# A change to a kernel

A Trainium2 kernel in raw Bass. Each change is traced through the code before it is run; then its result is given, and at the end why.

## The kernel

This version passes the check below. Parts that the changes do not touch are left out, as marked.

~~~python
from contextlib import ExitStack
import numpy as np
import concourse.bass as bass
from concourse import mybir
F32 = mybir.dt.float32
F32R = mybir.dt.float32r
BF16 = mybir.dt.bfloat16
I32 = mybir.dt.int32
U32 = mybir.dt.uint32
ALU = mybir.AluOpType
ACT = mybir.ActivationFunctionType
AX = mybir.AxisListType
P = 128
BATCH, SEQ, D = 2, 1024, 256
T = BATCH * SEQ
NT = T // P
DC = D // P
NG = 4
GT = NT // NG
EPS = 1e-5
STATES, RANK = 16, 128
E0, E1 = 8, 60
# ... lines 23 to 27 left out
K1 = 4
# ... lines 29 to 36 left out
HEADS, QK = 16, 64
class Route:
    def __init__(self, tiles_n, slots, result, etab_dram, w13_dram, w2_dram, routed, n_weights):
        self.tiles_n, self.routed, self.n_weights = tiles_n, routed, n_weights
        self.slots, self.result, self.etab_dram = slots, result, etab_dram
        self.w13_dram, self.w2_dram = w13_dram, w2_dram
        self.zero_dmas = -(-routed * P // ZERO_ROWS)
# ... lines 44 to 50 left out
def build(nc, x_in, a_log, d_param, xproj, dtproj, dt_bias, w13_0, w2_0,
          router1, w13_1, w2_1, shared13, shared2, wqk, wv_pairs, wo_h, gate_logit, rope, out):
    ctx = ExitStack()
    with ctx:
        def sb(name, shape, dt=F32):
            return ctx.enter_context(nc.sbuf_tensor(name, shape, dt))
        def sem(name):
            return ctx.enter_context(nc.semaphore(name))
        def dram(name, shape, dt=F32):
            return nc.dram_tensor(name, shape, dt).ap()
        ps = ctx.enter_context(nc.psum_tensor("ps", [P, 8, 512], F32))
# ... lines 62 to 69 left out
        xn = sb("xn", [P, NT, D])
        ident = sb("ident", [P, P])
        ident_b = sb("ident_b", [P, P], BF16)
        before = sb("before", [P, P], BF16)
        ones_b = sb("ones_b", [P, P], BF16)
        zero_b = sb("zero_b", [P, P], BF16)
        iota_e = sb("iota_e", [P, E1])
        iota_p = sb("iota_p", [P, 1])
        neg_half = sb("neg_half", [P, NT])
# ... lines 79 to 81 left out
        stat = sb("stat", [P, 2, NT])
        base0 = ExitStack()
        def sb0(name, shape, dt=F32):
            return base0.enter_context(nc.sbuf_tensor(name, shape, dt))
# ... lines 86 to 170 left out
        R0 = Route(TILES0, sorted0, result0, etab0, w13_0, w2_0, TILES0, E0)
# ... lines 172 to 181 left out
        ring_buffers(R0, 0, lambda name, shape, dt=F32: shared_memory[name] if name in shared_memory else sb0(name, shape, dt))
        base0.close()
        def sbk(name, shape, dt=F32):
            return ctx1.enter_context(nc.sbuf_tensor(name, shape, dt))
        ctx1 = ExitStack()
        xnr = sbk("xnr", [P, DC, T], F32R)
        xnl = sbk("xnl", [P, DC, T], F32R)
# ... lines 189 to 191 left out
        negmax = sbk("negmax", [P, 2, 8])
# ... lines 193 to 200 stand in the diff
        def sba(name, shape, dt=F32):
            return att.enter_context(nc.sbuf_tensor(name, shape, dt))
        slot_w = sbk("slot1", [P, K1, NT], U32)
        weight_w = sbk("weight1", [P, NT, 8])
# ... lines 205 to 213 stand in the diff
        wr = sba("wr", [P, 2, 2, DC, P], F32R)
# ... lines 215 to 221 left out
        rope_t = sba("rope_t", [P, 2, SEQ])
# ... lines 223 to 229 left out
        over = ExitStack()
# ... lines 231 to 236 stand in the diff
        route_buffers(R1, 1, E1, K1, lambda n, sh, dt=F32: route_early[n] if n in route_early else sbo(n, sh, dt), E1 + 1,
                            lambda n, sh, dt=F32: kept[n], E1 + 1)
        iota_b = sbo("iota_b", [P, E1], BF16)
        idx_b = sbo("idx_b", [P, K1, NT], BF16)
        neg_top = sbo("neg_top", [P, NT])
        soft = sbo("soft", [P, E1])
# ... lines 243 to 245 left out
        def sbm(name, shape, dt=F32):
            return over3.enter_context(nc.sbuf_tensor(name, shape, dt))
        ring_buffers(R1, 1, lambda n, sh, dt=F32: early[n] if n in early else sbm(n, sh, dt))
# ... lines 249 to 263 left out
        s_var = sem("variance_ready")
        s_rstd = sem("rstd_ready")
        s_xn = sem("xn_ready")
# ... lines 267 to 295 left out
        s_par1 = sem("params1_loaded")
        s_gate = sem("gate_step")
        s_gact = sem("gate_exp")
        s_xnT1_ps = sem("xn1T_in_psum")
        s_xnT1 = sem("xn1T_copied")
        s_split = sem("xn1_split")
        s_wraw = sem("head_weights_loaded")
        s_wsc = sem("head_weights_scaled")
        s_ws = sem("head_weights_split")
# ... lines 305 to 321 left out
        s_a7 = sem("bank7_swapped")
        s_e7 = sem("bank7_taken")
        s_t2 = sem("rotated")
        s_cols = sem("slot_columns_copied")
        s_staged = sem("token_tile_staged")
        s_rot = sem("rotation_added")
        s_qr = sem("qk_rounded")
        s_ql = sem("qk_split")
# ... lines 330 to 332 left out
        s_w1a = sem("weights1_exp")
        s_xnr = sem("xn1_rounded")
        s_logit = sem("logits1_copied")
        s_top = sem("top_differences_ready")
        s_rank = sem("ranks1_taken")
        s_kept = sem("scan_mask_made")
        R1.shared_added = sem('shared_added')
# ... lines 340 to 350 left out
        def w(eng, s, value):
            if not isinstance(value, int) or value > 0:
                eng.wait_ge(s, value)
        PAIRS = STATES // 2
        def state_pairs(eng, body, after_first=lambda b: None):
# ... lines 356 to 362 left out
            def step(ins):
                n[0] += 1
                ins.then_inc(r.step, 1)
                v.wait_ge(r.step, n[0])
# ... lines 367 to 409 left out
        def route_pe(pe, r):
            pe.wait_ge(r.m_ready, 1)
            half = r.E // 2
            for c in range(2):
                o = ps[:, 4 + c, 0:half * NT]
                mm = r.m[:, c * half:(c + 1) * half].rearrange("p e i -> p (e i)")
                cx = r.cumx[:, c * half:(c + 1) * half].rearrange("p e i -> p (e i)")
                pe.matmul(o, before[:], mm, start=True, stop=False)
                pe.matmul(o, ones_b[:], cx, start=False, stop=True)
            pe.matmul(ps[:, 6, 0:r.E], ones_b[:], r.cum[:, :, NT - 1], start=True, stop=True).then_inc(r.ranks_ready, 1)
# ... lines 420 to 439 left out
        def tile_steps(eng, r, fn, near_end=None):
# ... lines 441 to 563 left out
        def gather_pool(g, r, tiles):
            if tiles[0] == 0:
                for q in range(RING):
                    g.wait_ge(r.stored[q], 16 * r.routed // RING + r.stored_before)
            for i in tiles:
                for k in range(r.K):
                    n = i * r.K + k
                    if n >= 4:
                        g.wait_ge(r.added, n - 3)
                    g.indirect_dma_start(r.got[:, n % 4, :], None, r.result[:, :],
                                         bass.IndirectOffsetOnAxis(ap=r.slot[:, k, i:i + 1], axis=0)).then_inc(r.gathered[n % 4], 16)
# ... lines 575 to 596 left out
            def first():
                g.wait_ge(s_shw, 32)
# ... lines 599 to 649 left out
        def shared_dve(v):
            done = [0]
# ... lines 652 to 689 left out
        PAIRS_H = HEADS // 2
# ... lines 691 to 704 left out
        def piece_fill(pair, hh, p):
            return second_fill(pair, p) if hh else first_fill(pair, (Q0, K0, Q1, K1_)[p])
# ... lines 707 to 710 left out
        def heads_loop(eng, body):
            def four(hp, ends):
# ... lines 713 to 732 stand in the diff
            for c in range(DC):
                last = three(pe, ps[:, bank, :], wr[:, slot, which, c], wl[:, slot, which, c], xnr[:, c, sl], xnl[:, c, sl], c == 0, c == DC - 1)
            last.then_inc(s_b7, 1)
        def att_pe(pe):
# ... lines 737 to 769 left out
            def output(it, g, hh):
# ... lines 771 to 773 left out
                for j in range(2 * g + 2):
                    c0 = P if j == 2 * g + 1 else 0
                    last = pe.matmul(ps[:, 6, c0:2 * P], v[:, j, hd], pt[g % 2][:, j, c0:2 * P], start=j == 0, stop=j == 2 * g + 1)
                last.then_inc(s_b6, 1)
            def project_out(it, g, slot):
                pe.wait_ge(s_e6, project_fill(it, g) - 1)
                for a in range(2):
# ... lines 781 to 806 stand in the diff
                            if p == 0 and next_b == 0:
                                pe.wait_ge(s_ws, 2 * hp + c // 3 * 2 + (1 - hh) + 1)
                            piece(p, next_b, 1 - hh, piece_fill(pair, hh, p))
                        if g >= 0:
                            output(it, g, hh)
                        elif not first(it):
                            if hh == 1:
                                pe.wait_ge(s_e7, value_fill(pair, 3))
# ... lines 815 to 831 left out
        def swap(act, n, p, fill, bank=7):
            act.wait_ge(s_b7, fill)
# ... lines 834 to 839 stand in the diff
                    act.wait_ge(s_T, CHUNKS * it + ci + 1)
# ... lines 841 to 843 left out
                    cols = slice((qt % 2) * P, (qt % 2 + 1) * P)
                    act.copy(pt[g % 2][:, j0:j1, cols], ps[:, 4 + ci % 2, 0:(j1 - j0) * P].rearrange("p (j q) -> p j q", q=P)).then_inc(s_pl, 1)
# ... lines 846 to 856 left out
            def rounded(n, p, buf):
                act.wait_ge(s_rot, n + 1)
                act.copy(qkr[:, buf, p % 2, (p // 2) * 512:(p // 2 + 1) * 512], t1[:, p % 2, :]).then_inc(s_qr, 1)
            def output(it, g):
                act.wait_ge(s_b6, output_fill(it, g))
                act.copy(otr[:], ps[:, 6, 0:2 * P]).then_inc(s_otr, 1)
            def softmax_sums(i):
# ... lines 864 to 883 stand in the diff
                def take_output(qt):
                    if qt > 0:
                        output(it, qt // 2 - 1)
                    elif not first(it):
                        output(it - 1, 3)
                for qt in range(8):
                    probs(it, qt)
                    if qt % 2 == 0:
# ... lines 892 to 898 left out
                        if not last:
                            swap(act, n0 + p, p, piece_fill(pair, hh, p))
# ... lines 901 to 904 left out
                        if qt != 2:
# ... lines 906 to 991 stand in the diff
            v.wait_ge(s_w1, 1)
            v.reciprocal(R1.weight[:, :, K1:6], R1.weight[:, :, K1:6]).then_inc(s_w1, 1)
            v.wait_ge(s_w1, 2)
            v.tensor_tensor(R1.weight[:, :, 0:K1], R1.weight[:, :, 0:K1], R1.weight[:, :, 5:6].to_broadcast([P, NT, K1]), ALU.mult).then_inc(s_w1, 1)
            v.wait_ge(s_w1, 3)
        def split_qk(v, h, slot):
            v.wait_ge(s_wraw, (h + 1) * 16)
            for part in range(2):
                sl = slice(part * QK, (part + 1) * QK)
# ... lines 1001 to 1005 left out
            v.tensor_tensor(wl[:, slot], wraw[:], wr[:, slot].bitcast(F32), ALU.subtract).then_inc(s_ws, 1)
        def split_values(v, hp):
# ... lines 1008 to 1010 left out
            v.tensor_tensor(wvl[:], wvraw[:], wvr[:].bitcast(F32), ALU.subtract).then_inc(s_wvs, 1)
        def split_wo(v, h, slot):
            v.wait_ge(s_wor, (h + 1) * 16)
# ... lines 1014 to 1019 stand in the diff
                cols = (qn + 1) * P
# ... lines 1021 to 1023 left out
                dve.tensor_tensor(diagonal, diagonal, mask[:], ALU.add).then_inc(s_masked, 1)
# ... lines 1025 to 1027 left out
            def rest(n, p, buf):
                dve.wait_ge(s_qr, n + 1)
                o = (slice(None), buf, p % 2, slice((p // 2) * 512, (p // 2 + 1) * 512))
                dve.tensor_tensor(qkl[o], t1[:, p % 2, :], qkr[o].bitcast(F32), ALU.subtract).then_inc(s_ql, 1)
            def turned(n, p, bank=7):
                dve.wait_ge(s_a7, n + 1)
                w(dve, s_ql, n - 1)
                dve.tensor_tensor(t1[:, p % 2, :], ps[:, bank, :], rope_t[:, 0, (p // 2) * 512:(p // 2 + 1) * 512], ALU.mult).then_inc(s_e7, 1)
# ... lines 1036 to 1041 left out
            def add_out(it, g, b_out, par):
                dve.wait_ge(s_b6, project_fill(it, g))
                for a in range(2):
                    qn = 2 * g + a
                    i = b_out * 8 + qn
                    last = dve.scalar_tensor_tensor(xr[:, i, :], ps[:, 6, a * D:(a + 1) * D], rinv[:, par, qn:qn + 1], xr[:, i, :], ALU.mult, ALU.add)
                last.then_inc(s_e6, 1)
            def invert(it, g, par):
# ... lines 1050 to 1070 stand in the diff
                it, pair = 4 * hp + c, 2 * hp + c // 2
                b, hh = c // 2, c % 2
                prev_b = ((c + 3) % 4) // 2
                n0 = 4 * (it + 1)
                for qt in range(8):
# ... lines 1076 to 1089 left out
                    else:
# ... lines 1091 to 1093 left out
                            add_out(it, qt // 2 - 1, b, hh)
                        elif not first(it):
# ... lines 1096 to 1107 stand in the diff
                    if qt == 1 and c == 3 and not last_pair(hp):
                        dve.wait_ge(s_b7, first_fill(pair, V67))
                        split_qk(dve, 2 * hp + 3, 1)
                    if qt == 3 and c == 3 and not last_pair(hp):
# ... lines 1112 to 1116 left out
                    if qt == 3 and c == 0 and not first(it):
                        dve.wait_ge(s_b6, project_fill(it - 1, 3))
                        split_wo(dve, 2 * hp + 1, 1)
# ... lines 1120 to 1126 stand in the diff
                g.tensor_tensor(sw[64:128, p % 2, :], sw[64:128, p % 2, :], rope_t[64:128, 1, (p // 2) * 512:(p // 2 + 1) * 512], ALU.mult).then_inc(s_t2, 1)
# ... lines 1128 to 1135 stand in the diff
                g.tensor_copy(slot_cols[:].unsqueeze(2), R1.slot[:, 2 * part:2 * part + 2, bass.ds(tile, 1)]).then_inc(s_cols, 1)
                if part == 0:
                    g.tensor_copy(staged[:], xn[:, bass.ds(tile, 1), :].rearrange("p o d -> p (o d)")).then_inc(s_staged, 1)
                    g.wait_ge(s_staged, tile + 1)
                g.wait_ge(s_cols, 3 * before + 2)
                g.tensor_tensor(fence[:], iota_p[:], iota_p[:], ALU.add).then_inc(s_cols, 1)
                for k in range(2):
                    g.indirect_dma_start(R1.slots, bass.IndirectOffsetOnAxis(ap=slot_cols[:, k:k + 1], axis=0),
                                         staged[:], None).then_inc(R1.scattered, 16)
                g.wait_ge(R1.scattered, 32 * before + 32)
# ... lines 1146 to 1163 stand in the diff
        def att_sp(sp):
            def load_qk(h):
                w(sp, s_ws, h)
# ... lines 1167 to 1234 left out
        def _(g):
            n = [0]
            def step(ins):
                n[0] += 1
                ins.then_inc(s_const, 1)
                g.wait_ge(s_const, n[0])
# ... lines 1241 to 1259 left out
            def weigh(b, j):
                for q in range(2):
                    it = 2 * j + q
                    g.wait_ge(s_crow[q], 16 * (j + 1))
                    for c in range(DC):
                        g.wait_ge(s_scan, 2 * it + c + 1)
                        w(g, s_ysum, 2 * it + c - 3)
                        g.tensor_tensor(hc[:, q, c], state[:, q, c], crow[:, q], ALU.mult).then_inc(s_hc, 1)
# ... lines 1268 to 1287 stand in the diff
        N_CONST = 10
        @block.vector
        def _(v):
            def ln(layer):
                def statistics(q):
                    sl = slice(q * GT, (q + 1) * GT)
                    n = 2 * (layer * NG + q)
                    if layer == 0:
                        v.wait_ge(s_x[q], 16)
                    else:
                        gather_dve(v, R0, range(q * GT, (q + 1) * GT))
                        v.wait_ge(R0.added, GT * (q + 1))
                    for i in range(q * GT, (q + 1) * GT):
                        last = v.bn_stats(bn[:, i, :], xr[:, i, :])
                    last.then_inc(s_ln, 1)
                    v.wait_ge(s_ln, n + 1)
                    for i in range(q * GT, (q + 1) * GT):
                        last = v.bn_aggr(mean_var[:, i, :], bn[:, i, :])
                    last.then_inc(s_ln, 1)
                    v.wait_ge(s_ln, n + 2)
                    v.tensor_scalar(stat[:, 0, sl], mean_var[:, sl, 1], EPS, None, ALU.add).then_inc(s_var, 1)
                def normalise(q):
                    v.wait_ge(s_rstd, layer * NG + q + 1)
# ... lines 1311 to 1323 stand in the diff
                v.wait_ge(s_xb, q + 1)
                v.tensor_copy(bcT[:, q * 512:(q + 1) * 512], ps[0:BCR, 6 + q % 2, :]).then_inc(s_bcc, 1)
            v.wait_ge(R0.logits_ready, 1)
# ... lines 1327 to 1398 left out
            def gstep(ins):
                gs[0] += 1
                ins.then_inc(s_gate, 1)
                v.wait_ge(s_gate, gs[0])
            v.wait_ge(s_gact, 1)
            gstep(v.tensor_scalar(gsc[:], gsc[:], 1.0, None, ALU.add))
            gstep(v.reciprocal(gsc[:], gsc[:]))
            gstep(v.tensor_scalar(gsc[:, 1, :], gsc[:, 1, :], -1.0, 1.0, ALU.mult, ALU.add))
            gstep(v.tensor_scalar(gsc[:], gsc[:], QK ** -0.5, None, ALU.mult))
# ... lines 1408 to 1413 stand in the diff
            ln(1)
            att_dve(v)
            v.wait_ge(s_e6, ALL_OUTPUTS)
            v.wait_ge(s_e7, ALL_BANK7)
# ... lines 1418 to 1420 left out
        def _(act):
# ... lines 1422 to 1458 left out
            def terms(b, j):
                for q in range(2):
# ... lines 1461 to 1470 left out
                    for c in range(DC):
                        w(act, s_scan, 2 * it + c - 3)
                        act.activation(decay[:, q, c], delta[:, c, b * SEQ:(b + 1) * SEQ], ACT.Exp,
                                       scale=aneg[:, c, bass.ds(n, 1)]).then_inc(s_dec, 1)
            state_pairs(act, terms)
            experts_act(act, R0)
# ... lines 1477 to 1498 stand in the diff
        @block.tensor
        def _(pe):
            pe.wait_ge(s_const, N_CONST)
            for q in range(NG + 1):
                if q < NG:
                    pe.wait_ge(s_xn, q + 1)
# ... lines 1505 to 1597 left out
            for i in range(NT // 2):
                if i >= 2:
                    pe.wait_ge(s_yadd, i - 1)
                for a in range(2):
                    for c in range(DC):
                        tt = 2 * i + a
# ... lines 1604 to 1634 stand in the diff
                shared_gate_up(pe, 0)
            experts_pe(pe, R1, first_shared)
            shared_pe(pe)
def layouts(v):
# ... lines 1639 to 1653 left out
    half = QK // 2
# ... lines 1655 to 1681 left out
~~~

## The check

Each version is built for the chip and then run in the instruction-level simulator with its race detector on. The run must end, and the outputs must be finite and agree with the reference within bounds. A version can fail by a data race, a semaphore race, a deadlock, NaN or inf, wrong values, a read of memory that it has not written, or a refusal by the build. The simulator fills memory that was never written with NaN and refuses most reads of bytes that still belong to an earlier tile.

## Change 1, to the kernel above

~~~diff
--- before.py
+++ after.py
@@ -193,8 +193,12 @@
         rw1 = sbk("rw1", [P, DC, E1 + 1])
         t1 = sbk("t1", [P, 2, 512])
         until_table = ExitStack()
-        route_early = {n: until_table.enter_context(nc.sbuf_tensor(n, sh, BF16))
-                       for n, sh in (("hot1", [P, K1, E1, NT]), ("keep1", [P, E1, NT]))}
+        keep1 = until_table.enter_context(nc.sbuf_tensor("keep1", [P, E1, NT], BF16))
+        until_hot = ExitStack()
+        xnT1_b1 = until_hot.enter_context(nc.sbuf_tensor("xnT1_b1", [P, DC, SEQ], F32))
+        until_hot.close()
+        hot1 = until_table.enter_context(nc.sbuf_tensor("hot1", [P, K1, E1, NT], BF16))
+        route_early = {"hot1": hot1, "keep1": keep1}
         until_table.close()
         early = {"w13r1": sbk("w13r1", [P, RING, DC, 2 * INNER]), "xs1": t1[:].rearrange("p a (b d) -> p (a b) d", d=D)}
         att = ExitStack()
@@ -205,9 +209,6 @@
         ecoli_w = sbk("ecoli1", [P, 1], I32)
         etab_w = sbk("etabrow1", [1, 192], I32)
         kept = {"slot1": slot_w, "weight1": weight_w, "ecoli1": ecoli_w, "etabrow1": etab_w}
-        until_heads = ExitStack()
-        xnT1 = until_heads.enter_context(nc.sbuf_tensor("xnT1", [P, DC, T], F32))
-        until_heads.close()
         qkr = sba("qkr", [P, 2, 2, SEQ], F32R)
         qkl = sba("qkl", [P, 2, 2, SEQ], F32R)
         wraw = sba("wraw", [P, 2, DC, P])
@@ -231,6 +232,10 @@
         def sbo(name, shape, dt=F32):
             return over.enter_context(nc.sbuf_tensor(name, shape, dt))
         pb = sbo("pb", [P, 2, SEQ])
+        until_values = ExitStack()
+        xnT1_b0 = until_values.enter_context(nc.sbuf_tensor("xnT1_b0", [P, DC, SEQ], F32))
+        until_values.close()
+        xnT1 = [xnT1_b0, xnT1_b1]
         v = sbo("v", [P, 8, 2 * P])
         pt = [sbo("pt0", [P, 6, 2 * P]), sbo("pt1", [P, 8, 2 * P])]
         R1 = Route(TILES1, sorted1, result1, etab1, w13_1, w2_1, TILES1, E1)
@@ -713,20 +718,35 @@
                 for c in range(4):
                     body(hp, c, ends and c == 3)
             four(0, False)
-            with eng.Fori(1, PAIRS_H - 1) as hp:
+            four(1, False)
+            with eng.Fori(2, PAIRS_H - 1) as hp:
                 four(hp, False)
             four(PAIRS_H - 1, True)
         def first(it):
             return isinstance(it, int) and it == 0
         def first_heads(hp):
             return isinstance(hp, int) and hp == 0
+        def second_heads(hp):
+            return isinstance(hp, int) and hp == 1
         def last_pair(hp):
             return isinstance(hp, int) and hp == PAIRS_H - 1
         def three(pe, out_ap, a_r, a_l, b_r, b_l, start, stop):
             pe.matmul(out_ap, a_r, b_r, start=start, stop=False)
             pe.matmul(out_ap, a_l, b_r, start=False, stop=False)
             return pe.matmul(out_ap, a_r, b_l, start=False, stop=stop)
-        FIRST_BANK = (6, 7, 0, 1)
+        FIRST_BANK = (6, 7, 6, 7)
+        RANK_EXPERTS = ((0, 28), (28, E1))
+        def router(pe, q):
+            pe.wait_ge(s_xnT1, q + 1)
+            for i in range(q * GT, (q + 1) * GT):
+                for c in range(DC):
+                    last = pe.matmul(ps[:, 4 + q // 2, (i % 8) * (E1 + 1):(i % 8 + 1) * (E1 + 1)],
+                                     xnT1[q // 2][:, c, (i % 8) * P:(i % 8 + 1) * P], rw1[:, c, :], start=c == 0, stop=c == DC - 1)
+            last.then_inc(R1.logits_ready, 1)
+        def take_logits(act, half):
+            act.wait_ge(R1.logits_ready, 2 * half + 2)
+            act.copy(R1.logit[:, 8 * half:8 * half + 8, :], ps[:, 4 + half, 0:8 * (E1 + 1)]
+                     .rearrange("p (i e) -> p i e", e=E1 + 1)).then_inc(s_logit, 1)
         def query_key(pe, p, target_b, slot, bank):
             which, half = p % 2, p // 2
             sl = slice(target_b * SEQ + half * 512, target_b * SEQ + half * 512 + 512)
@@ -781,26 +801,42 @@
                     sl = slice(a * P, (a + 1) * P)
                     last = three(pe, ps[:, 6, a * D:(a + 1) * D], otr[:, sl], otl[:, sl], wor[:, slot], wol[:, slot], True, True)
                 last.then_inc(s_b6, 1)
-            pe.wait_ge(s_xnr, NG)
-            pe.wait_ge(s_split, 2)
-            for p in range(2, 4):
-                query_key(pe, p, 0, 0, FIRST_BANK[p])
-            route_pe(pe, R1)
-            pe.wait_ge(s_ql, 4)
+            pe.wait_ge(s_xnT1, NG - 1)
+            pe.wait_ge(s_ql, 2)
             scores(0, 0, 0)
+            pe.wait_ge(s_xnT1, NG)
             scores(0, 1, 0)
-            pe.wait_ge(s_rank, 1)
-            pe.wait_ge(s_split, NG)
+            for q in range(2, 4):
+                router(pe, q)
+            def ranks(part):
+                e0, e1 = RANK_EXPERTS[part]
+                c0 = 0 if part else E1
+                pe.wait_ge(s_e7, piece_fill(1, 1, 1 + part))
+                if part == 0:
+                    pe.wait_ge(R1.m_ready, 1)
+                    pe.matmul(ps[:, 7, 0:E1], ones_b[:], R1.cum[:, :, NT - 1], start=True, stop=True)
+                o = ps[:, 7, c0:c0 + (e1 - e0) * NT]
+                pe.matmul(o, before[:], R1.m[:, e0:e1].rearrange("p e i -> p (e i)"), start=True, stop=False)
+                pe.matmul(o, ones_b[:], R1.cumx[:, e0:e1].rearrange("p e i -> p (e i)"), start=False, stop=True).then_inc(R1.ranks_ready, 1)
             def body(hp, c, last):
                 it, pair = 4 * hp + c, 2 * hp + c // 2
                 b, hh = c // 2, c % 2
                 next_b = ((c + 1) % 4) // 2
                 for qt in range(8):
+                    if first(it) and qt < 2:
+                        pe.wait_ge(s_logit, qt + 1)
+                    if first_heads(hp) and c == 1 and qt in (0, 4):
+                        pe.wait_ge(s_split, 3 + qt // 4)
                     transposes(it, qt)
                     if qt < 6:
                         scores(it, qt + 2, hh)
                     elif not last:
                         scores(it, qt + 2, 1 - hh)
+                    if first_heads(hp) and c == 3:
+                        if qt in (3, 5):
+                            ranks(qt // 2 - 1)
+                        if qt in (4, 6):
+                            pe.wait_ge(s_rank, qt // 2 - 1)
                     if qt % 2 == 0:
                         p, g = qt // 2, qt // 2 - 1
                         if not last:
@@ -834,6 +870,9 @@
             w(act, s_rot, n - 1)
             act.copy(sw[64:96, p % 2, :], ps[96:128, bank, :])
             act.copy(sw[96:128, p % 2, :], ps[64:96, bank, :]).then_inc(s_a7, 1)
+        def first_rounded(act, p):
+            act.wait_ge(s_rot, p + 1)
+            act.copy(qkr[:, 0, p % 2, (p // 2) * 512:(p // 2 + 1) * 512], t1[:, p % 2, :]).then_inc(s_qr, 1)
         def att_act(act):
             def probs(it, qt):
                 for ci, j0, j1 in chunks(qt):
@@ -864,20 +903,12 @@
                 act.activation(soft[:], R1.logit[:, i, 0:E1], ACT.Exp, bias=neg_top[:, i:i + 1],
                                accum_out=R1.weight[:, i, 5:6]).then_inc(s_w1a, 1)
                 act.wait_ge(s_w1a, i + 1)
-            act.wait_ge(s_split, NG)
-            for p in range(2):
-                rounded(p, p, 0)
-            for p in range(2, 4):
-                swap(act, p, p, p + 1, FIRST_BANK[p])
-            act.wait_ge(s_top, 2)
-            for i in range(NT):
-                softmax_sums(i)
-            for p in range(2, 4):
-                rounded(p, p, 0)
-            act.activation(R1.weight[:, :, 0:K1], R1.weight[:, :, 0:K1], ACT.Exp).then_inc(s_w1a, 1)
-            act.activation(R1.weight[:, :, K1], R1.logit[:, :, E1], ACT.Exp, scale=-1.0).then_inc(s_w1a, 1)
+            def round_tokens(q):
+                act.wait_ge(s_xnT1, q + 1)
+                act.copy(xnr[:, :, q * 512:(q + 1) * 512], xnT1[q // 2][:, :, (q % 2) * 512:(q % 2 + 1) * 512]).then_inc(s_xnr, 1)
             exp_tile(0, 0, 0)
             exp_tile(0, 1, 0)
+            take_logits(act, 1)
             def body(hp, c, last):
                 it, pair, hh = 4 * hp + c, 2 * hp + c // 2, c % 2
                 n0 = 4 * (it + 1)
@@ -906,86 +937,75 @@
                             take_output(qt)
                     elif qt < 6 or not last:
                         exp_tile(it, qt + 2, hh)
+                    if first(it):
+                        if qt == 0:
+                            rounded(3, 3, 0)
+                        if qt in (1, 3):
+                            round_tokens(2 + qt // 2)
+                    elif first_heads(hp) and c < 3:
+                        if c == 1 and qt == 0:
+                            act.wait_ge(s_top, 2)
+                        softmax_sums(8 * (c - 1) + qt)
+                    elif first_heads(hp) and qt == 1:
+                        act.activation(R1.weight[:, :, 0:K1], R1.weight[:, :, 0:K1], ACT.Exp).then_inc(s_w1a, 1)
+                        act.activation(R1.weight[:, :, K1], R1.logit[:, :, E1], ACT.Exp, scale=-1.0).then_inc(s_w1a, 1)
             heads_loop(act, body)
             output(ITS - 1, 3)
         def token_differences(v, q):
             sl = slice(q * 512, (q + 1) * 512)
             v.wait_ge(s_xnr, q + 1)
-            v.tensor_tensor(xnl[:, :, sl], xnT1[:, :, sl], xnr[:, :, sl].bitcast(F32), ALU.subtract).then_inc(s_split, 1)
-        def route1_start(v, while_indices):
-            r, done = R1, [0]
-            def step(ins):
-                done[0] += 1
-                ins.then_inc(r.step, 1)
-                v.wait_ge(r.step, done[0])
-            step(v.memset(r.ecmp[:], 1.0))
-            step(v.tensor_copy(iota_b[:], iota_e[:]))
-            for q in range(NG):
-                if q == NG - 1:
-                    token_differences(v, q)
-                v.wait_ge(s_logit, q + 1)
-                for i in range(q * GT, (q + 1) * GT):
-                    last = v.max(r.top[:, i, :], r.logit[:, i, 0:E1])
-                step(last)
-                for i in range(q * GT, (q + 1) * GT):
-                    last = v.max_index(r.idx[:, i, :], r.top[:, i, :], r.logit[:, i, 0:E1])
-                step(last)
-            v.wait_ge(s_kept, 2)
-            v.tensor_scalar(neg_top[:], r.top[:, :, 0], -1.0, None, ALU.mult).then_inc(s_top, 1)
-            v.tensor_tensor(r.weight[:, :, 0:K1], r.top[:, :, 0:K1], r.top[:, :, 0:1].to_broadcast([P, NT, K1]),
+            v.tensor_tensor(xnl[:, :, sl], xnT1[q // 2][:, :, (q % 2) * 512:(q % 2 + 1) * 512], xnr[:, :, sl].bitcast(F32), ALU.subtract).then_inc(s_split, 1)
+        routed = [0]
+        def step1(v, ins):
+            routed[0] += 1
+            ins.then_inc(R1.step, 1)
+            v.wait_ge(R1.step, routed[0])
+        def route1_top(v, half):
+            v.wait_ge(s_logit, half + 1)
+            for i in range(8 * half, 8 * half + 8):
+                last = v.max(R1.top[:, i, :], R1.logit[:, i, 0:E1])
+            step1(v, last)
+        def route1_index(v, half):
+            for i in range(8 * half, 8 * half + 8):
+                last = v.max_index(R1.idx[:, i, :], R1.top[:, i, :], R1.logit[:, i, 0:E1])
+            step1(v, last)
+        def route1_gaps(v):
+            v.tensor_scalar(neg_top[:], R1.top[:, :, 0], -1.0, None, ALU.mult).then_inc(s_top, 1)
+            v.tensor_tensor(R1.weight[:, :, 0:K1], R1.top[:, :, 0:K1], R1.top[:, :, 0:1].to_broadcast([P, NT, K1]),
                             ALU.subtract).then_inc(s_top, 1)
-            step(v.tensor_copy(idx_b[:], r.idx[:, :, 0:K1].rearrange("p i k -> p k i")))
-            for k in range(K1):
-                last = v.tensor_tensor(r.hot[:, k], iota_b[:].unsqueeze(2).to_broadcast([P, E1, NT]),
-                                       idx_b[:, k].unsqueeze(1).to_broadcast([P, E1, NT]), ALU.is_equal)
-            step(last)
-            while_indices()
-            step(v.tensor_tensor(r.m[:], r.hot[:, 0], r.hot[:, 1], ALU.add))
-            for k in range(2, K1):
-                step(v.tensor_tensor(r.m[:], r.m[:], r.hot[:, k], ALU.add))
-            step(v.tensor_tensor_scan(r.cum[:].rearrange("p e i -> p (e i)"), r.keep[:].rearrange("p e i -> p (e i)"),
-                                      r.m[:].rearrange("p e i -> p (e i)"), 0.0, ALU.mult, ALU.add))
-            v.tensor_tensor(r.cumx[:], r.cum[:], r.m[:], ALU.subtract).then_inc(r.m_ready, 1)
-            return done
-        def route1_ranks(v, done):
-            r = R1
-            def step(ins):
-                done[0] += 1
-                ins.then_inc(r.step, 1)
-                v.wait_ge(r.step, done[0])
-            v.wait_ge(r.ranks_ready, 1)
-            step(v.tensor_scalar(r.cnti[:], ps[:, 6, 0:E1], float(P - 1), None, ALU.add))
-            step(v.tensor_scalar(r.cnti[:], r.cnti[:], 7, None, ALU.arith_shift_right))
-            step(v.tensor_copy(r.tiles[:], r.cnti[:]))
-            step(v.tensor_tensor_scan(r.upto[:], r.ecmp[:], r.tiles[:], 0.0, ALU.mult, ALU.add))
-            step(v.tensor_tensor(r.base[:], r.upto[:], r.tiles[:], ALU.subtract))
-            step(v.tensor_scalar(r.base[:], r.base[:], float(P), None, ALU.mult))
-            half = E1 // 2
-            for c in range(2):
-                last = v.tensor_tensor(r.rank[:, c * half:(c + 1) * half],
-                                       ps[:, 4 + c, 0:half * NT].rearrange("p (e i) -> p e i", i=NT),
-                                       r.base[:, c * half:(c + 1) * half].unsqueeze(2).to_broadcast([P, half, NT]), ALU.add)
-            last.then_inc(s_rank, 1)
-            v.wait_ge(s_rank, 1)
-        def route1_slots(v, done, k):
-            r = R1
-            def step(ins):
-                done[0] += 1
-                ins.then_inc(r.step, 1)
-                v.wait_ge(r.step, done[0])
-            step(v.tensor_tensor(r.prod[:], r.rank[:], r.hot[:, k], ALU.mult))
-            step(v.tensor_reduce(r.slotf[:, k, :], r.prod[:].rearrange("p e i -> p i e"), AX.X, ALU.add))
-        def route1_table(v, done):
-            r = R1
-            def step(ins):
-                done[0] += 1
-                ins.then_inc(r.step, 1)
-                v.wait_ge(r.step, done[0])
-            v.tensor_copy(r.slot[:], r.slotf[:]).then_inc(r.slots_ready, 1)
-            step(v.tensor_scalar(r.ecmp[:], r.upto[:], iota_p[:, 0:1], None, ALU.is_le))
-            step(v.tensor_reduce(r.ecol[:, 0:1], r.ecmp[:], AX.X, ALU.add))
-            step(v.tensor_scalar(r.ecol[:, 1:2], r.ecol[:, 0:1], float(E1 - 1), None, ALU.min))
-            v.tensor_copy(r.ecoli[:], r.ecol[:, 1:2]).then_inc(r.tiles_known, 1)
+            step1(v, v.tensor_copy(idx_b[:], R1.idx[:, :, 0:K1].rearrange("p i k -> p k i")))
+        def route1_hot(v, k):
+            step1(v, v.tensor_tensor(R1.hot[:, k], iota_b[:].unsqueeze(2).to_broadcast([P, E1, NT]),
+                                     idx_b[:, k].unsqueeze(1).to_broadcast([P, E1, NT]), ALU.is_equal))
+        def route1_marks(v, k):
+            step1(v, v.tensor_tensor(R1.m[:], R1.m[:] if k > 1 else R1.hot[:, 0], R1.hot[:, k], ALU.add))
+        def route1_scan(v):
+            step1(v, v.tensor_tensor_scan(R1.cum[:].rearrange("p e i -> p (e i)"), R1.keep[:].rearrange("p e i -> p (e i)"),
+                                          R1.m[:].rearrange("p e i -> p (e i)"), 0.0, ALU.mult, ALU.add))
+        def route1_ranks(v, part):
+            e0, e1 = RANK_EXPERTS[part]
+            v.wait_ge(R1.ranks_ready, part + 1)
+            if part == 0:
+                step1(v, v.tensor_scalar(R1.cnti[:], ps[:, 7, 0:E1], float(P - 1), None, ALU.add))
+                step1(v, v.tensor_scalar(R1.cnti[:], R1.cnti[:], 7, None, ALU.arith_shift_right))
+                step1(v, v.tensor_copy(R1.tiles[:], R1.cnti[:]))
+                step1(v, v.tensor_tensor_scan(R1.upto[:], R1.ecmp[:], R1.tiles[:], 0.0, ALU.mult, ALU.add))
+                step1(v, v.tensor_tensor(R1.base[:], R1.upto[:], R1.tiles[:], ALU.subtract))
+                step1(v, v.tensor_scalar(R1.base[:], R1.base[:], float(P), None, ALU.mult))
+            c0 = 0 if part else E1
+            v.tensor_tensor(R1.rank[:, e0:e1], ps[:, 7, c0:c0 + (e1 - e0) * NT].rearrange("p (e i) -> p e i", i=NT),
+                            R1.base[:, e0:e1].unsqueeze(2).to_broadcast([P, e1 - e0, NT]), ALU.add).then_inc(s_rank, 1)
+        def route1_slots(v, k):
+            if k == 0:
+                v.wait_ge(s_rank, 2)
+            step1(v, v.tensor_tensor(R1.prod[:], R1.rank[:], R1.hot[:, k], ALU.mult))
+            step1(v, v.tensor_reduce(R1.slotf[:, k, :], R1.prod[:].rearrange("p e i -> p i e"), AX.X, ALU.add))
+        def route1_table(v):
+            v.tensor_copy(R1.slot[:], R1.slotf[:]).then_inc(R1.slots_ready, 1)
+            step1(v, v.tensor_scalar(R1.ecmp[:], R1.upto[:], iota_p[:, 0:1], None, ALU.is_le))
+            step1(v, v.tensor_reduce(R1.ecol[:, 0:1], R1.ecmp[:], AX.X, ALU.add))
+            step1(v, v.tensor_scalar(R1.ecol[:, 1:2], R1.ecol[:, 0:1], float(E1 - 1), None, ALU.min))
+            v.tensor_copy(R1.ecoli[:], R1.ecol[:, 1:2]).then_inc(R1.tiles_known, 1)
         def weights1(v):
             v.wait_ge(s_w1a, NT + 2)
             v.tensor_scalar(R1.weight[:, :, K1], R1.weight[:, :, K1], 1.0, None, ALU.add).then_inc(s_w1, 1)
@@ -1014,6 +1034,14 @@
             v.tensor_copy(wor[:, slot], woraw[:]).then_inc(s_wor2, 1)
             v.wait_ge(s_wor2, h + 1)
             v.tensor_tensor(wol[:, slot], woraw[:], wor[:, slot].bitcast(F32), ALU.subtract).then_inc(s_wos, 1)
+        def first_turned(dve, p):
+            dve.wait_ge(s_a7, p + 1)
+            w(dve, s_ql, p - 1)
+            dve.tensor_tensor(t1[:, p % 2, :], ps[:, FIRST_BANK[p], :], rope_t[:, 0, (p // 2) * 512:(p // 2 + 1) * 512], ALU.mult).then_inc(s_e7, 1)
+        def first_rest(dve, p):
+            dve.wait_ge(s_qr, p + 1)
+            o = (slice(None), 0, p % 2, slice((p // 2) * 512, (p // 2 + 1) * 512))
+            dve.tensor_tensor(qkl[o], t1[:, p % 2, :], qkr[o].bitcast(F32), ALU.subtract).then_inc(s_ql, 1)
         def att_dve(dve):
             def max_tile(it, qt, par):
                 qn, par = qt % 8, par if qt < 8 else 1 - par
@@ -1050,21 +1078,10 @@
                 dve.wait_ge(s_exp, 8 * it + 4 * g + 4)
                 dve.reciprocal(rinv[:, par, 4 * g:4 * g + 4], rowsum[:, par, 4 * g:4 * g + 4]).then_inc(s_rinv, 1)
                 dve.wait_ge(s_rinv, 2 * it + g + 1)
-            turned(0, 0, FIRST_BANK[0])
-            turned(1, 1, FIRST_BANK[1])
-            token_differences(dve, 2)
-            def second_pieces():
-                rest(0, 0, 0)
-                turned(2, 2, FIRST_BANK[2])
-                rest(1, 1, 0)
-                turned(3, 3, FIRST_BANK[3])
-            routed = route1_start(dve, second_pieces)
-            route1_ranks(dve, routed)
-            rest(2, 2, 0)
-            rest(3, 3, 0)
             dve.wait_ge(s_mask, 2)
             max_tile(0, 0, 0)
             max_tile(0, 1, 0)
+            rest(2, 2, 0)
             split_qk(dve, 1, 1)
             split_wo(dve, 1, 1)
             def body(hp, c, last):
@@ -1096,12 +1113,46 @@
                             add_out(it - 1, 3, prev_b, 1 - hh)
                         if hh == 0:
                             values(qt // 2, value_fill(pair, qt // 2))
-                    if first_heads(hp) and c < 2 and qt in (3, 7):
-                        route1_slots(dve, routed, 2 * c + qt // 4)
-                    if first_heads(hp) and c == 1 and qt == 7:
-                        route1_table(dve, routed)
-                    if first_heads(hp) and c == 2 and qt == 1:
-                        weights1(dve)
+                    if first(it):
+                        if qt == 0:
+                            rest(3, 3, 0)
+                        if qt == 1:
+                            route1_top(dve, 0)
+                        if qt == 2:
+                            token_differences(dve, 2)
+                        if qt == 3:
+                            route1_index(dve, 0)
+                        if qt == 4:
+                            token_differences(dve, 3)
+                        if qt == 5:
+                            route1_top(dve, 1)
+                        if qt == 6:
+                            route1_index(dve, 1)
+                        if qt == 7:
+                            route1_gaps(dve)
+                    if first_heads(hp) and c == 1 and qt % 2 == 1:
+                        route1_hot(dve, qt // 2)
+                    if first_heads(hp) and c == 2:
+                        if qt in (1, 3, 5):
+                            route1_marks(dve, qt // 2 + 1)
+                        if qt == 7:
+                            route1_scan(dve)
+                    if first_heads(hp) and c == 3:
+                        if qt == 0:
+                            dve.tensor_tensor(R1.cumx[:], R1.cum[:], R1.m[:], ALU.subtract).then_inc(R1.m_ready, 1)
+                        if qt in (3, 5):
+                            route1_ranks(dve, qt // 2 - 1)
+                        if qt == 7:
+                            route1_slots(dve, 0)
+                    if second_heads(hp) and c == 0 and qt in (1, 5):
+                        route1_slots(dve, 1 + qt // 4)
+                    if second_heads(hp) and c == 1:
+                        if qt == 1:
+                            route1_slots(dve, 3)
+                        if qt == 3:
+                            route1_table(dve)
+                        if qt == 5:
+                            weights1(dve)
                     if qt == 3 and c == 2 and not last_pair(hp):
                         dve.wait_ge(s_b7, piece_fill(pair - 1, 1, 3))
                         split_qk(dve, 2 * hp + 2, 0)
@@ -1120,7 +1171,7 @@
             heads_loop(dve, body)
             output(ITS - 1, 3)
             add_out(ITS - 1, 3, 1, 1)
-        def att_pool(g):
+        def att_pool(g, deviations):
             def rotate(it, p, fill):
                 n = 4 * it + p
                 g.wait_ge(s_a7, n + 1)
@@ -1128,8 +1179,11 @@
                 g.wait_ge(s_t2, n + 1)
                 g.wait_ge(s_e7, fill)
                 g.tensor_tensor(t1[64:128, p % 2, :], t1[64:128, p % 2, :], sw[64:128, p % 2, :], ALU.add).then_inc(s_rot, 1)
-            g.wait_ge(s_par1, 64)
-            for p in range(4):
+            rotate(0, 0, 1)
+            g.wait_ge(s_rot, 1)
+            deviations(NG - 1)
+            g.wait_ge(s_rstd, 2 * NG)
+            for p in range(1, 4):
                 rotate(0, p, p + 1)
             def scatter(tile, part, before):
                 g.tensor_tensor(fence[:], iota_p[:], iota_p[:], ALU.add).then_inc(s_cols, 1)
@@ -1146,18 +1200,21 @@
                 g.wait_ge(s_cols, 3 * before + 3)
             def body(hp, c, last):
                 it = 4 * hp + c
+                twice = second_heads(hp) and c >= 2 or last_pair(hp)
+                tile, job = (12 + c, 24 + 2 * c) if last_pair(hp) else (c - 2, 2 * (c - 2))
                 g.wait_ge(s_rot, 4 * it + 4)
-                if not first_heads(hp):
-                    scatter(2 * hp + c // 2, c % 2, it)
-                elif c >= 2:
-                    if c == 2:
-                        g.wait_ge(R1.zeroed, 16 * R1.zero_dmas)
-                        g.wait_ge(R1.slots_ready, 1)
-                    scatter(c - 2, 0, 2 * (c - 2))
+                if second_heads(hp) and c == 2:
+                    g.wait_ge(R1.zeroed, 16 * R1.zero_dmas)
+                    g.wait_ge(R1.slots_ready, 1)
+                if twice:
+                    scatter(tile, 0, job)
+                elif not first_heads(hp) and not second_heads(hp):
+                    scatter(2 * hp - 2 + c // 2, c % 2, it - 4)
                 for p in range(4):
-                    if p == 2 and first_heads(hp) and c >= 2:
-                        g.wait_ge(s_rot, 4 * it + 6)
-                        scatter(c - 2, 1, 2 * (c - 2) + 1)
+                    if p == 2 and twice:
+                        if not last:
+                            g.wait_ge(s_rot, 4 * it + 6)
+                        scatter(tile, 1, job + 1)
                     if not last:
                         rotate(it + 1, p, piece_fill(2 * hp + c // 2, c % 2, p))
             heads_loop(g, body)
@@ -1268,20 +1325,22 @@
             state_pairs(g, weigh)
             g.wait_ge(R0.scattered, 16 * NT)
             experts_pool(g, R0)
-            gather_pool(g, R0, range(GT))
-            for q in range(NG):
-                if q < NG - 1:
-                    gather_pool(g, R0, range((q + 1) * GT, (q + 2) * GT))
-                g.wait_ge(s_var, NG + q + 1)
-                g.tensor_tensor(stat[:, 1, q * GT:(q + 1) * GT], stat[:, 0, q * GT:(q + 1) * GT],
-                                neg_half[:, q * GT:(q + 1) * GT], ALU.pow).then_inc(s_rstd, 1)
-            g.wait_ge(s_xn, 2 * NG)
             g.memset(mask[:], 0.0).then_inc(s_mask, 1)
             g.wait_ge(s_mask, 1)
             g.affine_select(out=mask[:], in_=mask[:], compare_op=ALU.is_ge, fill=-1e9, base=0,
                             pattern=[[-1, P]], channel_multiplier=1).then_inc(s_mask, 1)
             g.wait_ge(s_mask, 2)
-            att_pool(g)
+            def deviations(q):
+                g.wait_ge(s_var, NG + q + 1)
+                g.tensor_tensor(stat[:, 1, q * GT:(q + 1) * GT], stat[:, 0, q * GT:(q + 1) * GT],
+                                neg_half[:, q * GT:(q + 1) * GT], ALU.pow).then_inc(s_rstd, 1)
+            gather_pool(g, R0, range(GT))
+            for q in range(NG - 1):
+                gather_pool(g, R0, range((q + 1) * GT, (q + 2) * GT))
+                deviations(q)
+            g.wait_ge(s_par1, 64)
+            g.wait_ge(s_rstd, 2 * NG - 1)
+            att_pool(g, deviations)
             g.wait_ge(s_e6, ALL_OUTPUTS)
             experts_pool(g, R1, shared_splits(g))
             gather_pool(g, R1, range(NT))
@@ -1311,13 +1370,29 @@
                     for i in range(q * GT, (q + 1) * GT):
                         last = v.tensor_scalar(xn[:, i, :], xr[:, i, :], mean_var[:, i, 0:1], stat[:, 1, i:i + 1], ALU.subtract, ALU.mult)
                     last.then_inc(s_xn, 1)
-                for q in range(NG):
-                    statistics(q)
-                    if q:
-                        normalise(q - 1)
-                    if layer == 1 and q >= 2:
-                        token_differences(v, q - 2)
-                normalise(NG - 1)
+                if layer == 0:
+                    for q in range(NG):
+                        statistics(q)
+                        if q:
+                            normalise(q - 1)
+                    normalise(NG - 1)
+                    return
+                statistics(0)
+                statistics(1)
+                normalise(0)
+                statistics(2)
+                token_differences(v, 0)
+                normalise(1)
+                statistics(3)
+                first_turned(v, 0)
+                normalise(2)
+                token_differences(v, 1)
+                first_turned(v, 1)
+                normalise(3)
+                first_rest(v, 0)
+                first_turned(v, 2)
+                first_rest(v, 1)
+                first_turned(v, 3)
             ln(0)
             v.wait_ge(s_const, N_CONST)
             for q in range(NG):
@@ -1408,6 +1483,8 @@
             split_qk(v, 0, 0)
             split_values(v, 0)
             split_wo(v, 0, 0)
+            v.memset(R1.ecmp[:], 1.0)
+            step1(v, v.tensor_copy(iota_b[:], iota_e[:]))
             v.memset(R1.keep[:], 1.0).then_inc(s_kept, 1)
             v.wait_ge(s_kept, 1)
             v.memset(R1.keep[:, :, 0:1], 0.0).then_inc(s_kept, 1)
@@ -1477,22 +1554,29 @@
             act.wait_ge(s_par1, 64)
             act.activation(gsc[:], gsc[:], ACT.Exp, scale=-1.0).then_inc(s_gact, 1)
             act.wait_ge(R1.zeroed, 16 * R1.zero_dmas)
-            for q in range(NG + 1):
-                if q == NG - 1:
-                    for p in range(2):
-                        swap(act, p, p, p + 1, FIRST_BANK[p])
-                if q < NG:
-                    act.wait_ge(s_xnT1_ps, q + 1)
-                    for c in range(DC):
-                        last = act.copy(xnT1[:, c, q * 512:(q + 1) * 512], ps[:, (q % 2) * 2 + c, :])
-                    last.then_inc(s_xnT1, 1)
-                    for c in range(DC):
-                        last = act.copy(xnr[:, c, q * 512:(q + 1) * 512], ps[:, (q % 2) * 2 + c, :])
-                    last.then_inc(s_xnr, 1)
-                if q:
-                    act.wait_ge(R1.logits_ready, q)
-                    act.copy(R1.logit[:, (q - 1) * GT:q * GT, :], ps[:, 5 - q % 2, 0:GT * (E1 + 1)]
-                             .rearrange("p (i e) -> p i e", e=E1 + 1)).then_inc(s_logit, 1)
+            def keep_tokens(q):
+                act.wait_ge(s_xnT1_ps, q + 1)
+                for c in range(DC):
+                    last = act.copy(xnT1[q // 2][:, c, (q % 2) * 512:(q % 2 + 1) * 512], ps[:, (q % 2) * 2 + c, :])
+                last.then_inc(s_xnT1, 1)
+            def round_turned(q):
+                for c in range(DC):
+                    last = act.copy(xnr[:, c, q * 512:(q + 1) * 512], ps[:, (q % 2) * 2 + c, :])
+                last.then_inc(s_xnr, 1)
+            keep_tokens(0)
+            round_turned(0)
+            swap(act, 0, 0, 1, FIRST_BANK[0])
+            keep_tokens(1)
+            round_turned(1)
+            swap(act, 1, 1, 2, FIRST_BANK[1])
+            first_rounded(act, 0)
+            keep_tokens(2)
+            take_logits(act, 0)
+            swap(act, 2, 2, 3, FIRST_BANK[2])
+            first_rounded(act, 1)
+            keep_tokens(3)
+            swap(act, 3, 3, 4, FIRST_BANK[3])
+            first_rounded(act, 2)
             att_act(act)
             experts_act(act, R1)
             shared_act(act)
@@ -1604,31 +1688,31 @@
                         last = pe.transpose(ps[:, i % 2, a * D + c * P:a * D + (c + 1) * P], delta[:, c, tt * P:(tt + 1) * P], ident[:])
                 last.then_inc(s_yT_ps, 1)
             experts_pe(pe, R0)
-            for q in range(NG + 1):
-                if q < NG:
-                    pe.wait_ge(s_xn, NG + q + 1)
-                    if q >= 2:
-                        pe.wait_ge(s_xnr, q - 1)
-                    for c in range(DC):
-                        for i in range(GT):
-                            last = pe.transpose(ps[:, (q % 2) * 2 + c, i * P:(i + 1) * P], xn[:, q * GT + i, c * P:(c + 1) * P], ident[:])
-                    last.then_inc(s_xnT1_ps, 1)
-                if q:
-                    if q == 1:
-                        pe.wait_ge(s_par1, 64)
-                    pe.wait_ge(s_xnT1, q)
-                    if q >= 3:
-                        pe.wait_ge(s_logit, q - 2)
-                    for i in range((q - 1) * GT, q * GT):
-                        for c in range(DC):
-                            last = pe.matmul(ps[:, 5 - q % 2, (i % GT) * (E1 + 1):(i % GT + 1) * (E1 + 1)], xnT1[:, c, i * P:(i + 1) * P],
-                                             rw1[:, c, :], start=c == 0, stop=c == DC - 1)
-                    last.then_inc(R1.logits_ready, 1)
-                if q == 2:
-                    pe.wait_ge(s_ws, 1)
-                    pe.wait_ge(s_split, 1)
-                    for p in range(2):
-                        query_key(pe, p, 0, 0, FIRST_BANK[p])
+            def turn_tokens(q):
+                pe.wait_ge(s_xn, NG + q + 1)
+                if q >= 2:
+                    pe.wait_ge(s_xnr, q - 1)
+                for c in range(DC):
+                    for i in range(GT):
+                        last = pe.transpose(ps[:, (q % 2) * 2 + c, i * P:(i + 1) * P], xn[:, q * GT + i, c * P:(c + 1) * P], ident[:])
+                last.then_inc(s_xnT1_ps, 1)
+            def first_piece(p):
+                w(pe, s_e7, p - 1)
+                query_key(pe, p, 0, 0, FIRST_BANK[p])
+            turn_tokens(0)
+            pe.wait_ge(s_par1, 64)
+            router(pe, 0)
+            pe.wait_ge(s_ws, 1)
+            pe.wait_ge(s_split, 1)
+            first_piece(0)
+            turn_tokens(1)
+            first_piece(1)
+            router(pe, 1)
+            turn_tokens(2)
+            pe.wait_ge(s_split, 2)
+            first_piece(2)
+            turn_tokens(3)
+            first_piece(3)
             att_pe(pe)
             def first_shared():
                 pe.wait_ge(s_shs, SHARED_SPLITS)
~~~

### Trace

1. Hunks in order.
   - SBUF: `keep1`, then `xnT1_b1`, closed, with `hot1` at the same place. The old `xnT1` leaves the `qkr` place. `xnT1_b0` is opened and closed just before `v`.
   - `heads_loop` peels hp=1; FIRST_BANK becomes (6,7,6,7).
   - New `router`/`take_logits` use banks 4 and 5; PE `ranks` uses bank 7.
   - ACT, DVE: rounding, differences and routing 1 are spread over head pairs 0 and 1.
   - Pool: scatter jobs are renumbered, `deviations(3)` follows the first rotation, the mask memset moves up.
   - The layer-1 prologues of DVE, ACT and PE are re-interleaved.

2. Space and aliases. `xnT1_b0` is 2·1024·4 = 8192 B and `v` is 8·256·4 = 8192 B, so b0 lies exactly under `v`. `keep1` is 60·16·2 = 1920 B and apart from b1. b1 takes 8192 B over `hot1`'s 7680 B, overhanging by 512 B into what follows. The next allocation there is `w13r1`, `[P, RING, DC, 2 * INNER]`; `xs1` over `t1` suggests RING 4, but INNER is not printed, so that end stays open. Peak space does not visibly grow.

3. Are b0 and b1 dead before reuse? DVE reads b0 in `token_differences(v, 0)` and `(v, 1)`, before its own value copies. PE reads b0 in routers 0 and 1, before the value matmuls whose bank-7 fills DVE must await. b1 is read by `round_tokens(2)` and `round_tokens(3)` (it 0, qt 1 and 3), `token_differences(2)` and `token_differences(3)` (qt 2 and 4) and routers 2 and 3. `route1_hot` writes at it 1, after `s_xnr` 4 and `s_logit` 2 were waited on by DVE. Both are ordered.

4. Prologue, run as four queues.
   - DVE: statistics 0, 1; normalise 0 needs `s_rstd` 5, which Pool gives after gather 1. Statistics 2. `token_differences(0)` needs `s_xnr` 1: PE turns tokens 0 on `s_xn` 5, ACT copies. Normalise 1, statistics 3.
   - `first_turned(0)` needs `s_a7` 1: PE `first_piece(0)` waits on `s_split` 1, already given, and ACT swaps.
   - Pool: `rotate(0, 0, 1)` wants `s_a7` 1 and `s_e7` 1, then `deviations(3)` wants `s_var` 8, given by statistics 3. Normalise 2 needs only `s_rstd` 7. Normalise 3 gets 8.
   - ACT `keep_tokens(2)` needs `s_xn` 7; `first_piece(2)` needs `s_split` 2 and `s_e7` 1; `swap(2)` needs `s_rot` 1. DVE `first_rest(0)` needs `s_qr` 1, earlier in ACT's order. `first_rest(1)` needs `s_qr` 2, which needs `s_rot` 2 from rotate 1.
   - `first_piece(3)` needs `s_e7` 2; `first_turned(3)` needs `s_ql` 2. `first_rounded(2)` needs `s_rot` 3.
   No cycle appears.

5. PSUM banks. `turn_tokens(2)` overwrites banks 0 and 1 after `s_xnr` 1, `turn_tokens(3)` banks 2 and 3 after `s_xnr` 2. For q = 2, 3 ACT reads PSUM only in `keep_tokens`, so `s_xnT1` 3 and then 4 before `scores(0, 0, 0)` and `scores(0, 1, 0)` are the right releases if each score tile takes one pair of banks (that line is not printed). Logits: 8·61 = 488 columns, inside 512. `transposes(0, 0)` waits for `s_logit` 1 and `(0, 1)` for 2, which frees banks 4 and 5.
   The Trainium skill's PSUM page says `first_mm` clears bits, not data, so finished neighbouring groups keep their sums; each router group ends before the next starts.

6. Ranks. At it 3, qt 3 PE waits for `piece_fill(1, 1, 1)`, so piece 1 has left bank 7. Counts take 60 columns, then 28·16 = 448, ending at 508; part 1 is 32·16 = 512. PE waits for `s_rank` 1 before piece 2 at qt 4 and for 2 before piece 3 at qt 6. DVE reads after `ranks_ready` 1 and 2. `m_ready` comes at qt 0. This needs DVE's turn of piece p to precede its rank step at the next odd tile. That line is left out, though the odd branch is shown carrying other work.

7. Removed waits. `s_kept` 2 is gone before the scan; both memsets of `keep` are DVE instructions, and DVE later waits for its own `s_ln` increments. The skill's Vector page warns that DRAIN does not protect an adjacent read; here many instructions and completion waits lie between. `ecmp` has the same cover plus `step1`.
   `s_ql` 4 shrinks to 2 before the first scores. Tiles 0 to 3 need only half 0. Tile 4 needs pieces 2 and 3. In steady state piece 3 is issued at qt 6 after the next iteration's first scores, so `scores` must already hold a later wait of its own; the body is left out.
   `s_split` NG becomes 3 at it 1, qt 0 and 4 at qt 4: pieces 0 and 1 of batch 1 use quarter 2, pieces 2 and 3 quarter 3. Correct.

8. Does delaying piece 3 upset `s_qr`? `rounded(3)` comes at the end of ACT's it 0, qt 0, and `rest(3)` at the end of DVE's. DVE `turned(4)` needs `s_ql` 3, given by `rest(2)` before the loop. ACT `swap(4)` needs `s_rot` 3. If ACT's body rounds piece 4 within the same qt 0, `s_qr` 4 would come from the wrong copy; if it rounds later, the order is right. Those body lines are left out. The prologue's order, swap of the next piece before rounding the last, hints at the later place. Not decided by printed lines.

9. Routing chain. Softmax tiles 8(c−1)+qt cover 0 to 15 over c = 1, 2, after `s_top` 2 from it 0, qt 7. The two Exps at c = 3 bring `s_w1a` to 18, the value `weights1` awaits. Hot 0–3 fall at it 1, qt 1, 3, 5, 7; marks 1–3 and the scan at it 2; slots 0 at it 3, 1 and 2 at it 4, 3 at it 5; then the table. Each has `step1`.

10. Scatter. hp=1: c=2 gives tile 0, jobs 0 and 1; c=3 tile 1, jobs 2 and 3. hp=2, c=0: tile 2, before = 4. hp=6, c=3: tile 11, job 23. hp=7: tile 12+c, jobs 24 to 31. All 16 tiles and 32 jobs occur once and in order. Pool waits for `slots_ready` at it 6, after DVE's table at it 5. A wait on `tiles_known` inside `att_sp`, if any, is not printed.

11. Moved mask. Pool now clears `mask` before the layer-0 gathers, without `s_xn` 2·NG. Whether `mask` or b0's place lies over R0's gather buffers depends on left-out allocations. b1's first write follows `s_xn` 7, hence all gathers.

12. Weighing. Every printed chain closes and the counts agree; no printed fault is found. The riskiest new access is `hot1` over b1, closed by `token_differences(3)` waiting for `s_xnr` 4 and by `route1_top(1)` waiting for `s_logit` 2. What remains is hidden: the place of `rounded` in ACT's body, and the memory under `mask` and b0. Should one of these bite, a data race would be the likeliest form. The forecast is a pass.

Verdict before the run: it passes the check (chance of passing: 64 in 100).

### Result

The version failed with a data race.

~~~text
RaceCondition: Serialization hazard (Pool instruction with Q7 core 4 reading SBUF partitions 64-79 then Pool instruction with Q7 core 0 reading SBUF partitions 64-79): the earlier instruction completes at semaphore $116 >= 64 and engine Pool has only waited for $116 >= 48 when the current instruction issues; two Q7 cores both reading, or both writing, the same 16 SBUF partitions at the same time can corrupt data and hang the Pool engine (seen on trn2 hardware). Make the Pool engine wait for the earlier instruction's completion before it issues the current one.
Earlier instruction:
I-1040 :  PL DMACopy out=[dt.float32@got0_set:[[1024, 128], [1, 256]]] in=[dt.float32@result0_set:[[256, 3072], [1, 256]], dt.uint32@slot0_set+12:[[16, 128], [1, 1]], R[Pool_last_index_1038]] queue=qPoolDynamic mode=Copy oob_is_err=True cce_op=AluOpType.bypass single_packet=False ant_dge_precooked=False  update:S[y_gathered_0]+=16
Current instruction:
I-1058 :  PL TensorTensor wait:S[bank7_swapped]>=1 out=[dt.float32@sw_set+65536:[[1024, 64], [1, 512]]] in=[dt.float32@sw_set+65536:[[1024, 64], [1, 512]], dt.float32@rope_t_set+132096:[[2048, 64], [1, 512]]] op=AluOpType.mult  update:S[rotated]++1
~~~

## Trying a fix

The DMA reads `slot0_set+12`, so it is the layer-0 gather of tile 12. It is the fourth gather on `y_gathered_0`, after tiles 0, 4 and 8, and completes at 64. `gather_pool` waits only for `added` up to 12, which covers 48. The current instruction is the sine product of `rotate(0, 0, 1)`. It starts at partition 64, so core 0 reads partitions 64-79, which core 4 reads for the gather. Its wait for `bank7_swapped` reaches back through `token_differences(0)` to `statistics(2)`, tiles 8 to 11. Replacing `g.wait_ge(s_xn, 2 * NG)` by `g.wait_ge(s_rstd, 2 * NG - 1)` removed the cover. Pool needs completion of gathers 12 to 15 before its first instruction starting at partition 64. `R0.added` at `NT` covers all four semaphores; later rotations follow `deviations(3)`.

~~~diff
--- before.py
+++ after.py
@@ -1341,4 +1341,5 @@
             g.wait_ge(s_par1, 64)
             g.wait_ge(s_rstd, 2 * NG - 1)
+            g.wait_ge(R0.added, NT)
             att_pool(g, deviations)
             g.wait_ge(s_e6, ALL_OUTPUTS)
~~~

DVE adds tile 15 in `statistics(3)`, after waiting for its gather, so the new wait covers all gathers. No deadlock follows: `statistics(3)` needs nothing from a rotation, and `rotate(0, 0, 1)` already needs `s_e7` 1, which DVE gives after it. No count or memory changes. The other switches between start partitions 0 and 64 have waits. The risk is a fault that this early stop hid, in the left-out body lines or the aliases. Chance of passing: 75 in 100.

The patched version passed the check.

The pass confirms that holding Pool until `R0.added` reaches 16 closes the pair, though the patched version was not run on a chip. The body of `gather_dve` is left out, so that each addition follows its own gather was inferred there; the 48 in the message and the pass agree with it. The cause names only the replaced `s_xn` wait; `deviations(3)`, with its wait for `s_var` 8, also stood before the rotation until the change moved it. The patch gives up an overlap of the first multiply with the last additions. Moving `g.wait_ge(s_e7, fill)` ahead of that multiply would serve too, but no run tested it.

## Why change 1 failed

The deciding rule, that two Q7 cores may not both read the same 16 partitions at once, comes from the message. Before the change, the waits that protected the first rotation included the fourth deviation's for `s_var` 8, and `g.wait_ge(s_xn, 2 * NG)`. Each implied that all 16 gathers had landed. The hazard is real on trn2, so on a chip an overlap could corrupt data or hang the Pool engine; not run there.

The trace in hindsight. Step 4 is where it went wrong. It wrote "Pool: `rotate(0, 0, 1)` wants `s_a7` 1 and `s_e7` 1, then `deviations(3)` wants `s_var` 8" and tested this order only for a cycle. It never asked which Pool instructions were still in flight at the multiply. `s_e7` 1, which does follow `statistics(3)`, is waited for only after that multiply.

Step 7, headed "Removed waits", looked at DVE and PE waits and not at Pool's. Step 11 named the lost `s_xn` 2·NG wait but tied it only to the places of `mask` and b0. Its remark that `s_xn` 7 follows all gathers is true for `b1`, yet Pool itself no longer waits for `s_xn` there.

Both halves of the fault are printed: `if n >= 4: g.wait_ge(r.added, n - 3)`, and the operand `sw[64:128, p % 2, :]`, unlike the full-height `stat` operation in `deviations`. Step 12's "no printed fault is found" was therefore false, and so was its claim that "What remains is hidden": the access that failed was this multiply, not `hot1` over b1.

To carry over. When a change moves or drops Pool waits after software-generated indirect DMAs, count which gathers Pool knows to be complete, by its own wait on them or through another engine's semaphore, before its next compute instruction. Check this above all where that operand starts at a partition other than 0, even if the two instructions share no tensor.
